# A change to a kernel

A Trainium2 kernel in raw Bass. Each change is traced through the code before it is run; then its result is given, and at the end why.

## The inputs

From the reference program:

~~~python
kernel_name = 'mk_audio_tower_d2_tok_audfeat512_r4_c654dd'
~~~

The reference program's inputs, by name, type and shape:

~~~text
x: float32 [16, 256, 64]
L0_tok_W: float32 [128, 320]
L0_tok_b: float32 [128]
L0_tok_gamma: float32 [128]
L0_tok_beta: float32 [128]
L0_attn_Wq: float32 [128, 128]
L0_attn_Wk: float32 [128, 128]
L0_attn_Wv: float32 [128, 128]
L0_attn_Wo: float32 [128, 128]
L0_attn_lq1: float32 [8]
L0_attn_lk1: float32 [8]
L0_attn_lq2: float32 [8]
L0_attn_lk2: float32 [8]
L0_attn_subln_w: float32 [16]
L0_attn_n1_w: float32 [128]
L0_attn_n1_b: float32 [128]
L0_attn_n2_w: float32 [128]
L0_attn_n2_b: float32 [128]
L0_attn_mln1_w: float32 [128]
L0_attn_mln1_b: float32 [128]
L0_attn_mW1: float32 [512, 128]
L0_attn_mb1: float32 [512]
L0_attn_mln2_w: float32 [512]
L0_attn_mln2_b: float32 [512]
L0_attn_mW2: float32 [128, 512]
L0_attn_mb2: float32 [128]
L0_ffn_ln1_g: float32 [128]
L0_ffn_ln1_b: float32 [128]
L0_ffn_wq: float32 [128, 128]
L0_ffn_wk: float32 [128, 128]
L0_ffn_wv: float32 [128, 128]
L0_ffn_wo: float32 [128, 128]
L0_ffn_ln2_g: float32 [128]
L0_ffn_ln2_b: float32 [128]
L0_ffn_wr: float32 [128, 64]
L0_ffn_w1: float32 [64, 128, 512]
L0_ffn_b1: float32 [64, 512]
L0_ffn_w2: float32 [64, 512, 128]
L0_ffn_b2: float32 [64, 128]
L1_attn_Wl: float32 [16, 128, 128]
L1_attn_bl: float32 [16, 128]
L1_attn_Wq: float32 [16, 128, 32]
L1_attn_Wk: float32 [16, 128, 32]
L1_attn_Wv: float32 [16, 128, 32]
L1_attn_Wo: float32 [128, 512]
L1_attn_bo: float32 [128]
L1_ffn_gate_w: float32 [128, 16]
L1_ffn_gate_b: float32 [16]
L1_ffn_w1: float32 [16, 128, 256]
L1_ffn_b1: float32 [16, 256]
L1_ffn_w2: float32 [16, 256, 128]
L1_ffn_b2: float32 [16, 128]
L1_ffn_gamma: float32 [16, 128]
L1_ffn_beta: float32 [16, 128]
~~~

## The kernel

This version passes the check below. Parts that the changes do not touch are left out, as marked.

~~~python
import numpy as np
import concourse.bass as bass
from concourse import mybir
from contextlib import ExitStack
F32 = mybir.dt.float32
U32 = mybir.dt.uint32
I32 = mybir.dt.int32
ALU = mybir.AluOpType
ACT = mybir.ActivationFunctionType
AX = mybir.AxisListType
P = 128
BATCH, FRAMES, CH = 16, 256, 64
CONTEXT = 5
SEQ = FRAMES - (CONTEXT - 1)
WIN = CONTEXT * CH
D = 128
TOK = SEQ // 2
TILES = 4
PAIR = TILES * TOK
ROUNDS = BATCH // 2
N_TOKENS = BATCH * SEQ
EPS = 1e-5
H0, HD0 = 16, 8
V0, VD0 = 8, 16
LAMBDA_INIT = 0.8 - 0.6 * float(np.exp(-0.3 * 0))
MLP = 512
H1, HD1 = 8, 16
E0, F0 = 64, 512
TOP = 2
CAP = 2 * (N_TOKENS * TOP // E0)
H2, HD2 = 16, 32
E1, F1 = 16, 256
EXPERTS_A_ROUND = 2
C_ROUNDS = E0 // EXPERTS_A_ROUND
DROPPED = 1 << 15
MASKED = -1e30
NC_F = MLP // P
ZERO_ROWS = 16
assert CAP == SEQ and LAMBDA_INIT > 0
PHASE_ROUNDS = {"S": 1, "A": ROUNDS, "B": ROUNDS, "C": C_ROUNDS, "D": ROUNDS}
class Signal:
    def __init__(self, sem, growth):
        self.sem, self.growth, self.start = sem, growth, {}
        total = 0
        for phase, rounds in PHASE_ROUNDS.items():
            self.start[phase] = total
            total += rounds * growth.get(phase, 0)
    def value(self, phase, i, n):
        base = self.start[phase] + n
        return i * self.growth.get(phase, 0) + base
def build(nc, T, out):
    with ExitStack() as ctx:
        build_in(nc, T, out, ctx)
def build_in(nc, T, out, ctx):
    def sb(name, shape, dt=F32):
        return ctx.enter_context(nc.sbuf_tensor(name, shape, dt))
    def part(of, at, shape):
        size = int(np.prod(shape[1:]))
        ap = of[0:shape[0], at:at + size]
        if len(shape) == 2:
            return ap
        names = "abc"[:len(shape) - 1]
        return ap.rearrange(f"p ({' '.join(names)}) -> p {' '.join(names)}", **dict(zip(names, shape[1:])))
    def parts(of, at, *shapes):
        found = []
        for shape in shapes:
            found.append(part(of, at, shape))
            at += int(np.prod(shape[1:]))
        assert at <= of.shape[1], at
        return found
    def signal(name, **growth):
        return Signal(ctx.enter_context(nc.semaphore(name)), growth)
    slot_x = nc.dram_tensor("slot_x", [E0 * CAP, D], F32, kind="Internal").ap()
    slot_y = nc.dram_tensor("slot_y", [E0 * CAP, D], F32, kind="Internal").ap()
    psS = [ctx.enter_context(nc.psum_tensor(f"psS{j}", [P, 512], F32)) for j in range(4)]
    psT = [ctx.enter_context(nc.psum_tensor(f"psT{j}", [P, 512], F32)) for j in range(2)]
    psO = ctx.enter_context(nc.psum_tensor("psO", [P, 512], F32))
    psG = ctx.enter_context(nc.psum_tensor("psG", [P, 512], F32))
    psPV = [psO, psG]
    LATE = 7232
    arena = sb("arena", [P, LATE + 2 * E1 * D])
    y_all = sb("y_all", [P, E1 * F1])
    ident = sb("ident", [P, P])
    before = sb("before", [P, P])
    ones = sb("ones", [P, P])
    frac = sb("frac", [P, P])
    causal = sb("causal", [TOK, TOK])
    eps_t = sb("eps_t", [P, 32])
    mhalf = sb("mhalf", [P, 32])
    iota_i = sb("iota_i", [P, E0], I32)
    iota_f = sb("iota_f", [P, E0])
    colv = {n: sb("c_" + n, [P, 1]) for n in
            ("L0_tok_b", "L0_tok_gamma", "L0_tok_beta", "L0_attn_n1_w", "L0_attn_n1_b", "L0_attn_mln1_w",
             "L0_attn_mln1_b", "L0_ffn_ln1_g", "L0_ffn_ln1_b", "sub_w", "sub_w8")}
    colc = {n: sb("k_" + n, [P, NC_F]) for n in ("L0_attn_mb1", "L0_attn_mln2_w", "L0_attn_mln2_b")}
    rowb = {n: sb("r_" + n, [TOK, T[n].shape[0]]) for n in
            ("L0_attn_n2_w", "L0_attn_n2_b", "L0_ffn_ln2_g", "L0_ffn_ln2_b", "L1_attn_bo", "L1_ffn_gate_b",
             "L0_attn_lq1", "L0_attn_lk1", "L0_attn_lq2", "L0_attn_lk2")}
    beta_e = sb("beta_e", [E1, D])
    zero_t, nat_tok, nat_q, nat_k, nat_v, nat_o, nat_m1, nat_m2, nat_fq, nat_fk, nat_b1, nat_bl, nat_wo1, nat_b11, \
        w2raw, w2w, b2m_row, mb2_row, qkv1 = parts(
            arena, 0, [126, ZERO_ROWS * D], [P, WIN], [P, P], [P, P], [P, P], [P, P], [P, NC_F, P], [P, MLP], [P, D],
            [P, D], [E0, F0], [H2, D], [P, H2 * HD2], [E1, F1], [P, NC_F, D], [P, NC_F, D], [1, D], [1, D],
            [P, 3, H2, HD2])
    nat = {"Wq": nat_q, "Wk": nat_k, "Wv": nat_v, "Wo": nat_o}
    wl = part(y_all, 0, [P, H2, D])
    gamma_b, b2_row1 = parts(arena, LATE, [TOK, E1, D], [1, E1, D])
    w_tok = sb("w_tok", [P, 3, D])
# ... lines 109 to 125 left out
    blt = sb("blt", [P, H2])
    wq2 = sb("wq2", [P, H2 * HD2])
    wk2 = sb("wk2", [P, H2 * HD2])
    wv2 = sb("wv2", [P, H2 * HD2])
    qb2 = sb("qb2", [P, 4])
    kb2 = sb("kb2", [P, 4])
    vb_row = sb("vb_row", [1, H2 * HD2])
    vb2 = sb("vb2", [TOK, H2 * HD2])
    wo2 = sb("wo2", [P, 4, D])
    gate_w = sb("gate_w", [P, E1])
# ... lines 136 to 147 left out
    slots_all = sb("slots_all", [TOK, ROUNDS * TILES * TOP], U32)
    hT = sb("hT", [P, PAIR])
    h = sb("h", [TOK, TILES, D])
    u = sb("u", [TOK, TILES, D])
    n_ = sb("n_", [TOK, TILES, D])
    m_ = sb("m_", [TOK, TILES, D])
    h1 = sb("h1", [TOK, TILES, D])
    xT = sb("xT", [P, PAIR])
    qT = sb("qT", [P, 4, PAIR])
    kT = sb("kT", [P, 4, PAIR])
    big, sq = qT, kT
    v17 = sb("v17", [TOK, TILES, 8, 17])
    nmax = sb("nmax", [TOK, 4, 2])
    prob = [sb(f"prob{j}", [TOK, 2, SEQ]) for j in range(2)]
    probT = [sb(f"probT{j}", [TOK, 2 * SEQ]) for j in range(2)]
    rden = sb("rden", [TOK, 2, 8])
    o_all = sb("o_all", [TOK, TILES, H2 * HD2])
    xw = o_all[:, :, 0:WIN]
    oc = sb("oc", [TOK, TILES * V0, VD0])
    ocs = sb("ocs", [TOK, TILES * V0, VD0])
    ms = sb("ms", [TOK, TILES * V0])
    ms1 = sb("ms1", [TOK, TILES * V0])
    ms2 = sb("ms2", [TOK, TILES * V0])
    ln_st = sb("ln_st", [TOK, TILES, 6])
    ln_mv = sb("ln_mv", [TOK, TILES, 2])
# ... lines 173 to 216 left out
    LN_B, LN_D = 7, 2
    FM_B, FM_D = 6, 2
    HEADS_B, HEADS_D = 2 * (H0 + H1), 2 * H2
    loaded = signal("loaded", S=0)
    loaded_e = signal("loaded_e", S=0)
    const_made = signal("const_made", S=0)
# ... lines 223 to 244 left out
    ln_eps = signal("ln_eps", B=LN_B, D=LN_D)
    ln_rstd = signal("ln_rstd", B=LN_B, D=LN_D)
    ln_out = signal("ln_out", B=LN_B, D=LN_D)
    fm_psum = signal("fm_psum", B=FM_B, D=FM_D)
    fm_ready = signal("fm_ready", B=FM_B, D=FM_D)
    q_psum = signal("q_psum", B=4 + 2, D=4)
    q_ready = signal("q_ready", B=4 + 2, D=4)
    k_psum = signal("k_psum", B=4 + 2, D=4)
    k_ready = signal("k_ready", B=4 + 2, D=4)
    v_psum = signal("v_psum", B=2, D=4)
    v_ready = signal("v_ready", B=2, D=4)
    scored = signal("scored", B=HEADS_B, D=HEADS_D)
    maxed = signal("maxed", B=HEADS_B, D=HEADS_D)
    probs = signal("probs", B=HEADS_B, D=HEADS_D)
    turned = signal("turned", B=HEADS_B, D=HEADS_D)
    taken = [signal(f"taken{j}", B=HEADS_B // 2, D=HEADS_D // 2) for j in range(2)]
    mixed = signal("mixed", B=HEADS_B, D=HEADS_D)
    recip = signal("recip", B=HEADS_B // 4, D=HEADS_D // 4)
    normed = signal("normed", B=HEADS_B // 4, D=HEADS_D // 4)
    chain = signal("chain", B=29, D=14)
    diff_ms = signal("diff_ms", B=1)
    diff_e = signal("diff_e", B=1)
    diff_r = signal("diff_r", B=1)
    diff_out = signal("diff_out", B=1)
    proj_psum = signal("proj_psum", B=2, D=1)
# ... lines 270 to 284 left out
    N = EXPERTS_A_ROUND
# ... lines 286 to 316 left out
    def hold(eng, sig, phase, i, n):
        eng.wait_ge(sig.sem, sig.value(phase, i, n))
    def hold_apart(eng, sig, phase, i, n):
        name = str(eng.engine)
        if name not in due:
            due[name] = eng.alloc_register(f"due_{len(due)}")
        eng.reg_mov(due[name], sig.value(phase, i, n))
        eng.wait_ge(ready.sem, 1)
        eng.wait_ge(sig.sem, due[name])
    def bc(ap, axis, shape):
        return ap.unsqueeze(axis).broadcast_to(shape)
    tile = lambda t: slice(t * TOK, (t + 1) * TOK)
    def column(name):
        return T[name].rearrange("(p o) -> p o", o=1)
# ... lines 331 to 356 left out
    ]
    def heads(ap, n, hd):
        return ap.rearrange("p (n d) -> p n d", d=hd)
    turns = [(nat_tok[:, 0:128], w_tok[:, 0, :], None), (nat_tok[:, 128:256], w_tok[:, 1, :], None),
             (nat_tok[:, 256:320], w_tok[0:64, 2, :], None)]
# ... lines 362 to 372 left out
    RING = 4
    N_TURNS = len(turns)
    STEP_MEAN, STEP_B2, STEP_B2B, STEP_QKV, STEP_QB, STEP_KB, STEP_VB, STEP_VBB = (
        N_TURNS + 1, N_TURNS + 2, N_TURNS + 3, N_TURNS + 4, N_TURNS + 4 + H2, N_TURNS + 5 + H2,
        N_TURNS + 6 + H2, N_TURNS + 7 + H2)
    def take_turned(eng, copy, phase, i, off, m, causal_):
        hold(eng, turned, phase, i, off + m + 1)
        if m >= 2:
            hold(eng, mixed, phase, i, off + m - 1)
        if causal_:
            copy(eng, probT[m % 2][:, 0:SEQ], psT[m % 2][0:TOK, 0:SEQ])
            copy(eng, probT[m % 2][:, SEQ + TOK:2 * SEQ], psT[m % 2][0:TOK, SEQ + TOK:2 * SEQ]).then_inc(taken[m % 2].sem, 1)
        else:
            copy(eng, probT[m % 2][:, :], psT[m % 2][0:TOK, 0:2 * SEQ]).then_inc(taken[m % 2].sem, 1)
    def gates(dve, v, phase, i, link):
        hold(dve, top_exp, phase, i, 1)
        link(phase, i, v.tensor_scalar(den[:, :], ex[:, :], 1.0, None, ALU.add))
        link(phase, i, v.reciprocal(gate[:, :, 0], den[:, :]))
        link(phase, i, v.tensor_tensor(gate[:, :, 1], ex[:, :], gate[:, :, 0], ALU.mult))
    CONSTS = 3 + 3 + 6 + 1 + 4 + 1
    CLEARS = E0 * CAP // (126 * ZERO_ROWS)
    block = ctx.enter_context(nc.Block())
    @block.sync
    def _(sp):
        for dst, src in loads:
            sp.dma_start(dst, src, allow_slow_non_contiguous=True).then_inc(loaded.sem, 16)
        sp.wait_ge(const_made.sem, CONSTS)
        rows = slot_x.rearrange("(n p r) d -> n p (r d)", p=126, r=ZERO_ROWS)
        for n in range(rows.shape[0]):
            sp.dma_start(rows[n], zero_t[:, :]).then_inc(cleared.sem, 16)
        with sp.Fori(0, ROUNDS) as i:
            hold_apart(sp, win_psum, "A", i, 0)
# ... lines 405 to 411 left out
        for dst, src in expert_loads:
            sp.dma_start(dst, src, allow_slow_non_contiguous=True).then_inc(loaded_e.sem, 16)
        with sp.Fori(0, C_ROUNDS) as i:
            for s in range(2):
# ... lines 416 to 427 left out
    def _(pool):
        g = nc.gpsimd
        g.memset(ident[:, :], 0.0).then_inc(const_made.sem, 1)
        g.memset(before[:, :], 1.0).then_inc(const_made.sem, 1)
        g.memset(causal[:, :], 0.0).then_inc(const_made.sem, 1)
        pool.wait_ge(const_made.sem, 3)
        g.affine_select(out=ident[:, :], in_=ident[:, :], compare_op=ALU.not_equal, fill=1.0, base=0,
                        pattern=[[-1, P]], channel_multiplier=1).then_inc(const_made.sem, 1)
        g.affine_select(out=before[:, :], in_=before[:, :], compare_op=ALU.is_gt, fill=0.0, base=0,
                        pattern=[[1, P]], channel_multiplier=-1).then_inc(const_made.sem, 1)
        g.affine_select(out=causal[:, :], in_=causal[:, :], compare_op=ALU.is_ge, fill=MASKED, base=0,
                        pattern=[[-1, TOK]], channel_multiplier=1).then_inc(const_made.sem, 1)
        g.memset(ones[:, :], 1.0).then_inc(const_made.sem, 1)
        g.memset(frac[:, :], 1.0 / MLP).then_inc(const_made.sem, 1)
        g.memset(eps_t[:, :], EPS).then_inc(const_made.sem, 1)
        g.memset(mhalf[:, :], -0.5).then_inc(const_made.sem, 1)
        g.memset(zero_t[:, :], 0.0).then_inc(const_made.sem, 1)
        g.memset(carry[:, :], 0.0).then_inc(const_made.sem, 1)
        g.iota(iota_i[:, :], pattern=[[1, E0]], base=0, channel_multiplier=0).then_inc(const_made.sem, 1)
        for w in (wq0, wk0, wq1, wk1):
            g.memset(w[:, :, :], 0.0).then_inc(const_made.sem, 1)
        g.memset(v17[:, :, :, VD0:VD0 + 1], 1.0).then_inc(const_made.sem, 1)
        pool.wait_ge(bn_link.sem, 1)
        g.tensor_tensor(bn_e[:, :], bn_mv[:, 1:2], eps_t[:, 0:1], ALU.add).then_inc(bn_pool.sem, 1)
        pool.wait_ge(bn_pool.sem, 1)
        g.tensor_tensor(bn_r[:, :], bn_e[:, :], mhalf[:, 0:1], ALU.pow).then_inc(bn_pool.sem, 1)
        def rstd(phase, i, k, n, src, e_sig, mid, r_sig, dst, given):
            hold_apart(pool, given, phase, i, k + 1)
            g.tensor_tensor(mid, src, eps_t[0:TOK, 0:n], ALU.add).then_inc(e_sig.sem, 1)
            hold_apart(pool, e_sig, phase, i, k + 1)
            g.tensor_tensor(dst, mid, mhalf[0:TOK, 0:n], ALU.pow).then_inc(r_sig.sem, 1)
        def norm(phase, i, k):
            rstd(phase, i, k, TILES, ln_mv[:, :, 1], ln_eps, ln_e[:, :], ln_rstd, ln_r[:, :], ln_aggr)
        with pool.Fori(0, ROUNDS) as i:
# ... lines 462 to 471 left out
            for t in range(TILES):
                for k in range(TOP):
                    c = t * TOP + k
                    g.indirect_dma_start(out=slot_x, out_offset=bass.IndirectOffsetOnAxis(ap=slot_u[:, c:c + 1], axis=0),
                                         in_=x2[:, t, :], in_offset=None, bounds_check=E0 * CAP - 1,
                                         oob_is_err=False).then_inc(scattered.sem, 16)
        with pool.Fori(0, C_ROUNDS) as i:
            for s in range(2):
# ... lines 480 to 484 left out
        with pool.Fori(0, ROUNDS) as i:
            hold_apart(pool, idx_ready, "D", i, 1)
            for c in range(TILES * TOP):
                g.indirect_dma_start(out=gy[:, c, :], out_offset=None, in_=slot_y,
                                     in_offset=bass.IndirectOffsetOnAxis(ap=slot_c[:, c:c + 1], axis=0),
                                     bounds_check=E0 * CAP - 1, oob_is_err=False).then_inc(gathered.sem, 16)
            norm("D", i, 0)
            norm("D", i, 1)
            def scale(e):
                s = e % 2
                rstd("D", i, e, TILES, e_mv[s][:, :, 1], me_e, e_e[:, :], me_r, e_r[:, :], me_var)
                hold_apart(pool, me_r, "D", i, e + 1)
                g.tensor_tensor(e_s[s][:, :], e_r[:, :], comb[:, :, e], ALU.mult).then_inc(me_scale.sem, 1)
            scale(0)
            for e in range(E1):
# ... lines 500 to 502 left out
                g.tensor_tensor(nrg[:, :, :], nrm[e % 2][:, :, :], bc(gamma_b[:, e, :], 1, [TOK, TILES, D]),
                                ALU.mult).then_inc(me_g.sem, 1)
                hold_apart(pool, me_g, "D", i, e + 1)
                g.tensor_tensor(acc[:, :, :], acc[:, :, :], nrg[:, :, :], ALU.add).then_inc(me_acc.sem, 1)
                hold_apart(pool, me_acc, "D", i, e + 1)
    @block.scalar
    def _(act):
# ... lines 510 to 517 left out
        def feature_major(phase, i, k, weight, bias):
            hold(act, fm_psum, phase, i, k + 1)
            more = {}
            if weight is not None:
                more["scale"] = weight[:, :]
            if bias is not None:
                more["bias"] = bias[:, :]
            a.activation(xT[:, :], psG[:, 0:PAIR], ACT.Identity, **more).then_inc(fm_ready.sem, 1)
        def queries(phase, i, k, groups, scale, bias):
            for g in range(groups):
                hold(act, q_psum, phase, i, k + g + 1)
                more = {"bias": bias[:, g:g + 1]} if bias is not None else {}
                a.activation(qT[:, g, :], psS[g][:, 0:PAIR], ACT.Identity, scale=scale, **more).then_inc(q_ready.sem, 1)
        def attention(phase, i, off, steps, causal_):
            for m in range(steps + 1):
                if m < steps:
                    hold(act, maxed, phase, i, off + m + 1)
                    if m >= 2:
                        hold(act, turned, phase, i, off + m - 1)
                    for t in range(2):
                        keys = TOK if causal_ and t == 0 else SEQ
                        last = a.activation(prob[m % 2][:, t, 0:keys], psS[m % 4][0:TOK, t * 256:t * 256 + keys],
                                            ACT.Exp, bias=nmax[:, m % 4, t:t + 1])
                    last.then_inc(probs.sem, 1)
                if m >= 1 and (m - 1) % 2 == 1:
                    take(act, phase, i, off, m - 1, causal_)
        def take_copy(eng, dst, src):
            return nc.scalar.copy(dst, src) if eng is act else nc.vector.tensor_copy(dst, src)
        def take(eng, phase, i, off, m, causal_):
            take_turned(eng, take_copy, phase, i, off, m, causal_)
        act.wait_ge(bn_ready.sem, 1)
# ... lines 549 to 579 left out
        with act.Fori(0, ROUNDS) as i:
            feature_major("D", i, 0, None, None)
            queries("D", i, 0, 4, 1.0, qb2)
            attention("D", i, 0, 2 * H2, True)
            for c in range(4):
                hold(act, cat_psum, "D", i, c + 1)
# ... lines 586 to 596 left out
                                 bias=b1e[:, c, e:e + 1]).then_inc(mu_act.sem, 1)
    @block.vector
    def _(dve):
        v = nc.vector
        count = [0]
        def step(ins):
            count[0] += 1
            ins.then_inc(dve_link.sem, 1)
            dve.wait_ge(dve_link.sem, count[0])
        dve.wait_ge(const_made.sem, CONSTS)
        dve.wait_ge(loaded.sem, 16 * len(loads))
        v.tensor_copy(iota_f[:, :], iota_i[:, :])
        v.memset(w2m[:, :, D:D + 1], 1.0 / MLP)
        v.tensor_scalar(colv["sub_w8"][:, :], colv["sub_w"][:, :], 1.0 - LAMBDA_INIT, None, ALU.mult)
        for w, src in ((wq1, nat_fq), (wk1, nat_fk)):
            v.tensor_copy(w[:, :, :].rearrange("p g (j s) -> p (g j) s", s=32)[:, :, 0:HD1], heads(src[:, :], H1, HD1))
        for j, (x, y) in enumerate((("lq1", "lk1"), ("lq2", "lk2"))):
            step(v.tensor_tensor(lam_t[:, j, :], rowb["L0_attn_" + x][:, :], rowb["L0_attn_" + y][:, :], ALU.mult))
        v.tensor_reduce(lam_s[:, :], lam_t[:, :, :], AX.X, ALU.add)
        for k, (src, dst, hd) in enumerate(turns):
            dve.wait_ge(prep_psum.sem, k + 1)
            rows, cols = src.shape[1], src.shape[0]
            ps = psS[k % RING][0:rows, 0:cols]
            v.tensor_copy(dst, ps if hd is None else heads(ps, cols // hd, hd)).then_inc(prep_done.sem, 1)
        dve.wait_ge(prep_done.sem, N_TURNS)
        for c in range(NC_F):
            last = v.tensor_scalar(w2w[:, c, :], w2raw[:, c, :], colc["L0_attn_mln2_w"][:, c:c + 1], None, ALU.mult)
        last.then_inc(prep_pool.sem, 1)
        dve.wait_ge(prep_psum.sem, STEP_MEAN)
# ... lines 626 to 630 left out
        v.tensor_copy(b2m[:, :], psS[2][0:TOK, 0:D]).then_inc(prep_done.sem, 1)
        for n in range(H2):
            dve.wait_ge(prep_psum.sem, STEP_QKV + n)
            for x, w in enumerate((wq2, wk2, wv2)):
                last = v.tensor_copy(w[:, n * HD2:(n + 1) * HD2], psS[n % RING][:, x * HD2:(x + 1) * HD2])
            last.then_inc(prep_done.sem, 1)
        for k, dst in ((STEP_QB, qb2), (STEP_KB, kb2)):
# ... lines 638 to 646 left out
        with dve.Fori(0, ROUNDS) as i:
            for c in range(3):
                rows = P if c < 2 else WIN - 2 * P
                hold(dve, win_psum, "A", i, c + 1)
                if c == 0:
                    hold(dve, conv_psum, "A", i, 0)
                v.tensor_copy(big[0:rows, c, :], psS[c][0:rows, 0:PAIR]).then_inc(win_T.sem, 1)
            hold_apart(dve, y_ready, "A", i, 1)
            v.bn_stats(y_stats[:, bass.ds(i * 6, 6)], y_all[:, bass.ds(i * PAIR, PAIR)]).then_inc(y_counted.sem, 1)
        dve.wait_ge(y_counted.sem, ROUNDS)
        v.bn_aggr(bn_mv[:, :], y_stats[:, :]).then_inc(bn_link.sem, 1)
        dve.wait_ge(bn_pool.sem, 2)
        v.tensor_tensor(bn_s[:, :], bn_r[:, :], colv["L0_tok_gamma"][:, :], ALU.mult).then_inc(bn_link.sem, 1)
        dve.wait_ge(bn_link.sem, 2)
        v.tensor_tensor(bn_m[:, :], bn_mv[:, 0:1], bn_s[:, :], ALU.mult).then_inc(bn_link.sem, 1)
        dve.wait_ge(bn_link.sem, 3)
        v.tensor_tensor(bn_c[:, :], colv["L0_tok_beta"][:, :], bn_m[:, :], ALU.subtract).then_inc(bn_ready.sem, 1)
        done = [0]
        def link(phase, i, ins):
            done[0] += 1
            ins.then_inc(chain.sem, 1)
            hold_apart(dve, chain, phase, i, done[0])
        def chain_ends(phase):
            assert done[0] == chain.growth[phase], (phase, done[0])
            done[0] = 0
        def norm(phase, i, k, src, dst):
            for t in range(TILES):
                last = v.bn_stats(ln_st[:, t, :], src[t])
            last.then_inc(ln_stats.sem, 1)
            hold_apart(dve, ln_stats, phase, i, k + 1)
            for t in range(TILES):
                last = v.bn_aggr(ln_mv[:, t, :], ln_st[:, t, :])
            last.then_inc(ln_aggr.sem, 1)
            hold(dve, ln_rstd, phase, i, k + 1)
            for t in range(TILES):
                last = v.tensor_scalar(dst[:, t, :], src[t], ln_mv[:, t, 0:1], ln_r[:, t:t + 1], ALU.subtract, ALU.mult)
            last.then_inc(ln_out.sem, 1)
            hold(dve, ln_out, phase, i, k + 1)
        def tiles(x):
            return [x[:, t, :] for t in range(TILES)]
        def keys(phase, i, k, groups, bias):
            for g in range(groups):
                hold(dve, k_psum, phase, i, k + g + 1)
                src = psS[g][:, 0:PAIR]
                ins = v.tensor_copy(kT[:, g, :], src) if bias is None else v.tensor_scalar(kT[:, g, :], src, bias[:, g:g + 1], None, ALU.add)
                ins.then_inc(k_ready.sem, 1)
        def attention(phase, i, off, H, vd, o, causal_):
            steps = 2 * H
            group0 = off // 4
            def maximum(m):
                hold(dve, scored, phase, i, off + m + 1)
                s = psS[m % 4]
                if causal_:
                    v.tensor_reduce(nmax[:, m % 4, 0:1], s[0:TOK, 0:TOK], AX.X, ALU.max, negate=True)
                    v.tensor_reduce(nmax[:, m % 4, 1:2], s[0:TOK, 256:256 + SEQ], AX.X, ALU.max, negate=True).then_inc(maxed.sem, 1)
                else:
                    v.tensor_reduce(nmax[:, m % 4, :], s[0:TOK, :].rearrange("p (t k) -> p t k", t=2)[:, :, 0:SEQ],
                                    AX.X, ALU.max, negate=True).then_inc(maxed.sem, 1)
            def divide(m):
                gr = m // 4
                hold(dve, mixed, phase, i, off + m + 1)
                ps = psPV[gr % 2][0:TOK, 0:8 * (vd + 1)].rearrange("p (n t d) -> p n t d", n=4, t=2)
                rd = rden[:, gr % 2, :].rearrange("p (n t) -> p n t", n=4)
                v.reciprocal(rd, ps[:, :, :, vd]).then_inc(recip.sem, 1)
                hold(dve, recip, phase, i, group0 + gr + 1)
                b, n0 = m // H, m % H - 3
                dst = o[:, 2 * b:2 * b + 2, n0 * vd:(n0 + 4) * vd].rearrange("p t (n d) -> p n t d", n=4)
                v.tensor_tensor(dst, ps[:, :, :, 0:vd], bc(rd, 3, [TOK, 4, 2, vd]), ALU.mult).then_inc(normed.sem, 1)
            maximum(0)
            maximum(1)
            for m in range(steps):
                if m + 2 < steps:
                    maximum(m + 2)
                if m % 2 == 0:
                    take_turned(dve, lambda eng, dst, src: v.tensor_copy(dst, src), phase, i, off, m, causal_)
                if m >= 1 and (m - 1) % 4 == 3:
                    divide(m - 1)
            divide(steps - 1)
        with dve.Fori(0, ROUNDS) as i:
            done[0] = 0
            hold(dve, h_psum, "B", i, 1)
            link("B", i, v.tensor_copy(h[:, :, :], psG[0:TOK, :].rearrange("p (t d) -> p t d", t=TILES)))
            norm("B", i, 0, tiles(h), u)
            norm("B", i, 1, tiles(u), n_)
            keys("B", i, 0, 4, None)
            hold(dve, v_psum, "B", i, 1)
            v.tensor_copy(v17[:, :, :, 0:VD0], psG[0:TOK, :].rearrange("p (t n d) -> p t n d", t=TILES, d=VD0)).then_inc(v_ready.sem, 1)
            o0 = o_all[:, :, 0:H0 * VD0]
            attention("B", i, 0, H0, VD0, o_all, False)
            hold(dve, normed, "B", i, 2 * H0 // 4)
            for t in range(TILES):
                pair = o_all[:, t, 0:H0 * VD0].rearrange("p (n two d) -> p n two d", two=2, d=VD0)
                last = v.scalar_tensor_tensor(oc[:, t * V0:(t + 1) * V0, :], pair[:, :, 1, :], neg_lam[:, :], pair[:, :, 0, :], ALU.mult, ALU.add)
            link("B", i, last)
            link("B", i, v.tensor_tensor(ocs[:, :, :], oc[:, :, :], oc[:, :, :], ALU.mult))
            link("B", i, v.tensor_reduce(ms[:, :], ocs[:, :, :], AX.X, ALU.add))
            v.tensor_scalar(ms1[:, :], ms[:, :], 1.0 / VD0, None, ALU.mult).then_inc(diff_ms.sem, 1)
            hold(dve, diff_r, "B", i, 1)
            v.tensor_tensor(n_[:, :, :].rearrange("p t (n d) -> p (t n) d", d=VD0), oc[:, :, :], bc(ms[:, :], 2, [TOK, TILES * V0, VD0]),
                            ALU.mult).then_inc(diff_out.sem, 1)
            hold(dve, proj_psum, "B", i, 1)
            norm("B", i, 2, [psS[0][0:TOK, t * D:(t + 1) * D] for t in range(TILES)], n_)
            row = lambda n: bc(rowb[n][:, :], 1, [TOK, TILES, D])
            link("B", i, v.tensor_tensor(n_[:, :, :], n_[:, :, :], row("L0_attn_n2_w"), ALU.mult))
            link("B", i, v.tensor_tensor(n_[:, :, :], n_[:, :, :], row("L0_attn_n2_b"), ALU.add))
            link("B", i, v.tensor_tensor(h1[:, :, :], n_[:, :, :], u[:, :, :], ALU.add))
            norm("B", i, 3, tiles(h1), n_)
            link("B", i, v.tensor_tensor(h[:, :, :], h[:, :, :], h1[:, :, :], ALU.add))
            link("B", i, v.tensor_tensor(h[:, :, :], h[:, :, :], bc(b2m[:, :], 1, [TOK, TILES, D]), ALU.add))
            for c in range(NC_F):
                hold(dve, up_act, "B", i, c + 1)
                v.tensor_tensor(sq[:, c, :], big[:, c, :], big[:, c, :], ALU.mult).then_inc(up_sq.sem, 1)
            hold(dve, down_psum, "B", i, 1)
            for j in range(2):
                last = v.tensor_copy(mm[:, 2 * j:2 * j + 2, :], psT[j][0:TOK, 0:2 * (D + 2)].rearrange("p (t d) -> p t d", t=2)[:, :, D:D + 2])
            link("B", i, last)
            link("B", i, v.tensor_tensor(mm2[:, :], mm[:, :, 0], mm[:, :, 0], ALU.mult))
            v.tensor_tensor(mm2[:, :], mm[:, :, 1], mm2[:, :], ALU.subtract).then_inc(down_var.sem, 1)
            hold(dve, down_r, "B", i, 1)
            for t in range(TILES):
                at = (t % 2) * (D + 2)
                last = v.scalar_tensor_tensor(h[:, t, :], psT[t // 2][0:TOK, at:at + D], ln_r[:, t:t + 1], h[:, t, :], ALU.mult, ALU.add)
            link("B", i, last)
            norm("B", i, 4, tiles(h), u)
            norm("B", i, 5, tiles(u), n_)
            keys("B", i, 4, 2, None)
            hold(dve, v_psum, "B", i, 2)
            v.tensor_copy(v17[:, :, :, 0:HD1], psG[0:TOK, :].rearrange("p (t n d) -> p t n d", t=TILES, d=HD1)).then_inc(v_ready.sem, 1)
            attention("B", i, 2 * H0, H1, HD1, n_, False)
            hold(dve, proj_psum, "B", i, 2)
            link("B", i, v.tensor_tensor(u[:, :, :], u[:, :, :], psS[0][0:TOK, :].rearrange("p (t d) -> p t d", t=TILES), ALU.add))
            norm("B", i, 6, tiles(u), n_)
            link("B", i, v.tensor_tensor(n_[:, :, :], n_[:, :, :], row("L0_ffn_ln2_g"), ALU.mult))
            hold(dve, scattered, "B", i, 0)
            v.tensor_tensor(x2[:, :, :], n_[:, :, :], row("L0_ffn_ln2_b"), ALU.add).then_inc(x2_ready.sem, 1)
            hold_apart(dve, x2_ready, "B", i, 1)
            v.tensor_tensor(hx_all[:, bass.ds(i * (TILES * D), TILES * D)], h[:, :, :].rearrange("p t d -> p (t d)"),
                            u[:, :, :].rearrange("p t d -> p (t d)"), ALU.add)
            hold(dve, route_psum, "B", i, 1)
            link("B", i, v.tensor_copy(lg[:, :, :], psS[1][0:TOK, 0:TILES * E0].rearrange("p (t e) -> p t e", t=TILES)))
            for t in range(TILES):
# ... lines 788 to 793 left out
            link("B", i, v.tensor_copy(ixf[:, :, :], ix[:, :, 0:TOP]))
            pairs = [TOK, TILES * TOP, E0]
            ix8 = ixf[:, :, :].rearrange("p t k -> p (t k)")
            link("B", i, v.tensor_tensor(hot[:, :, :, :].rearrange("p t k e -> p (t k) e"), bc(iota_f[0:TOK, :], 1, pairs), bc(ix8, 2, pairs), ALU.is_equal))
# ... lines 798 to 800 left out
            link("B", i, v.tensor_tensor(pos_e[:, :, :], psT[0][0:TOK, 0:TILES * E0].rearrange("p (t e) -> p t e", t=TILES),
                                         bc(carry[0:TOK, :], 1, [TOK, TILES, E0]), ALU.add))
            v.tensor_tensor(carry[:, :], carry[:, :], psT[1][0:TOK, 0:E0], ALU.add)
            link("B", i, v.tensor_tensor(pos_h[:, :, :, :], hot[:, :, :, :], bc(pos_e[:, :, :], 2, [TOK, TILES, TOP, E0]), ALU.mult))
            link("B", i, v.tensor_reduce(pos[:, :], pos_h[:, :, :, :].rearrange("p t k e -> p (t k) e"), AX.X, ALU.add))
            v.tensor_scalar(slot_l[:, :], ix8, float(CAP), float(CAP - 1), ALU.mult, ALU.add)
            v.tensor_scalar(keep[:, :], pos[:, :], float(CAP), None, ALU.is_lt)
            link("B", i, v.scalar_tensor_tensor(slot_f[:, :], ix8, float(CAP), pos[:, :], ALU.mult, ALU.add))
            link("B", i, v.tensor_scalar(drop_f[:, :], keep[:, :], -float(DROPPED), float(DROPPED), ALU.mult, ALU.add))
            link("B", i, v.tensor_tensor(slot_s[:, :], slot_f[:, :], drop_f[:, :], ALU.add))
            v.tensor_copy(slot_u[:, :], slot_s[:, :]).then_inc(slots_ready.sem, 1)
            link("B", i, v.tensor_tensor(slot_l[:, :], slot_f[:, :], slot_l[:, :], ALU.min))
            v.tensor_copy(slots_all[:, bass.ds(i * (TILES * TOP), TILES * TOP)], slot_l[:, :])
            v.tensor_tensor(gates_all[:, bass.ds(i * (TILES * TOP), TILES * TOP)], gate[:, :, :].rearrange("p t k -> p (t k)"),
                            keep[:, :], ALU.mult).then_inc(round_done.sem, 1)
            chain_ends("B")
        with dve.Fori(0, C_ROUNDS) as i:
# ... lines 818 to 820 left out
            for s in range(2):
                hold(dve, ed_psum[s], "C", i, 1)
                hold(dve, ye_out[s], "C", i, 0)
                v.tensor_copy(ye[s][:, :, :], psT[s][0:TOK, 0:2 * D].rearrange("p (t d) -> p t d", t=2)).then_inc(ye_ready.sem, 1)
        v.memset(v33[:, :, :, HD2:HD2 + 1], 1.0)
        with dve.Fori(0, ROUNDS) as i:
            hold_apart(dve, round_done, "D", i, 0)
            v.tensor_copy(slot_c[:, :], slots_all[:, bass.ds(i * (TILES * TOP), TILES * TOP)]).then_inc(idx_ready.sem, 1)
            v.tensor_copy(gate_c[:, :], gates_all[:, bass.ds(i * (TILES * TOP), TILES * TOP)])
            link("D", i, v.tensor_copy(h[:, :, :].rearrange("p t d -> p (t d)"), hx_all[:, bass.ds(i * (TILES * D), TILES * D)]))
            hold(dve, gathered, "D", i, 16 * TILES * TOP)
            for k in range(TOP):
                for t in range(TILES):
                    c = t * TOP + k
                    last = v.scalar_tensor_tensor(h[:, t, :], gy[:, c, :], gate_c[:, c:c + 1], h[:, t, :], ALU.mult, ALU.add)
                link("D", i, last)
            norm("D", i, 0, tiles(h), u)
            keys("D", i, 0, 4, kb2)
            for t in range(TILES):
                hold(dve, v_psum, "D", i, t + 1)
                v.tensor_tensor(v33[:, t, :, 0:HD2], [psT[0], psT[1], psO, psG][t][0:TOK, :].rearrange("p (n d) -> p n d", d=HD2),
                                vb2[:, :].rearrange("p (n d) -> p n d", d=HD2), ALU.add).then_inc(v_ready.sem, 1)
            attention("D", i, 0, H2, HD2, o_all, True)
            hold(dve, proj_psum, "D", i, 1)
            link("D", i, v.tensor_tensor(h[:, :, :], h[:, :, :], psG[0:TOK, :].rearrange("p (t d) -> p t d", t=TILES), ALU.add))
            link("D", i, v.tensor_tensor(h[:, :, :], h[:, :, :], bc(rowb["L1_attn_bo"][:, :], 1, [TOK, TILES, D]), ALU.add))
            norm("D", i, 1, tiles(h), u)
            hold(dve, gate_psum, "D", i, 1)
            link("D", i, v.tensor_tensor(s16[:, :, :], psT[0][0:TOK, 0:TILES * E1].rearrange("p (t e) -> p t e", t=TILES),
                                         bc(rowb["L1_ffn_gate_b"][:, :], 1, [TOK, TILES, E1]), ALU.add))
            for t in range(TILES):
                last = v.max(mx[:, t, :], s16[:, t, :])
            link("D", i, last)
            v.tensor_tensor(dlt[:, :], mx[:, :, 1], mx[:, :, 0], ALU.subtract).then_inc(top_diff.sem, 1)
            for t in range(TILES):
                last = v.max_index(ix[:, t, :], mx[:, t, :], s16[:, t, :])
            link("D", i, last)
            link("D", i, v.tensor_copy(ixf[:, :, :], ix[:, :, 0:TOP]))
            pairs = [TOK, TILES * TOP, E1]
            link("D", i, v.tensor_tensor(hot1[:, :, :, :].rearrange("p t k e -> p (t k) e"), bc(iota_f[0:TOK, 0:E1], 1, pairs),
                                         bc(ixf[:, :, :].rearrange("p t k -> p (t k)"), 2, pairs), ALU.is_equal))
            gates(dve, v, "D", i, link)
            link("D", i, v.tensor_tensor(comb2[:, :, :, :].rearrange("p t k e -> p (t k) e"), hot1[:, :, :, :].rearrange("p t k e -> p (t k) e"),
                                         bc(gate[:, :, :].rearrange("p t k -> p (t k)"), 2, pairs), ALU.mult))
            v.tensor_tensor(comb[:, :, :], comb2[:, :, 0, :], comb2[:, :, 1, :], ALU.add).then_inc(comb_ready.sem, 1)
            hold(dve, combT_psum, "D", i, 1)
# ... lines 867 to 870 left out
            def stats(e):
                s = e % 2
                if e >= 2:
                    hold(dve, me_scale, "D", i, e - 1)
                hold(dve, md_psum, "D", i, e + 1)
                for t in range(TILES):
                    last = v.bn_stats(e_st[s][:, t, :], psT[s][0:TOK, t * D:(t + 1) * D])
                last.then_inc(me_stats.sem, 1)
                hold_apart(dve, me_stats, "D", i, e + 1)
                for t in range(TILES):
                    last = v.bn_aggr(e_mv[s][:, t, :], e_st[s][:, t, :])
                last.then_inc(me_var.sem, 1)
# ... lines 883 to 898 left out
    def _(pe):
        mmul = nc.tensor.matmul
        pe.wait_ge(const_made.sem, CONSTS)
        pe.wait_ge(loaded.sem, 16 * len(loads))
        for k, (src, dst, hd) in enumerate(turns):
            rows, cols = src.shape[1], src.shape[0]
            if k >= RING:
                pe.wait_ge(prep_done.sem, k - RING + 1)
            nc.tensor.transpose(psS[k % RING][0:rows, 0:cols], src, ident[0:cols, 0:cols]).then_inc(prep_psum.sem, 1)
        pe.wait_ge(prep_done.sem, N_TURNS)
        pe.wait_ge(prep_pool.sem, 1)
# ... lines 910 to 915 left out
        pe.wait_ge(prep_done.sem, STEP_B2)
        mmul(psS[2][0:TOK, 0:D], ones[0:1, 0:TOK], b2m_row[:, :], start=True, stop=True).then_inc(prep_psum.sem, 1)
        for n in range(H2):
            pe.wait_ge(prep_done.sem, max(STEP_B2B, STEP_QKV + n - RING))
# ... lines 920 to 930 left out
        pe.wait_ge(prep_done.sem, STEP_VB)
        mmul(psG[0:TOK, :], ones[0:1, 0:TOK], vb_row[:, :], start=True, stop=True).then_inc(prep_psum.sem, 1)
        pe.wait_ge(ready.sem, 1)
        with pe.Fori(0, ROUNDS) as i:
            hold(pe, win_in, "A", i, 16 * TILES)
            hold(pe, win_T, "A", i, 0)
            for c in range(3):
                cols = P if c < 2 else WIN - 2 * P
                for t in range(TILES):
                    last = nc.tensor.transpose(psS[c][0:cols, tile(t)], xw[:, t, c * P:c * P + cols], ident[0:TOK, 0:TOK])
                last.then_inc(win_psum.sem, 1)
            hold(pe, win_T, "A", i, 3)
            hold(pe, y_ready, "A", i, 0)
            for c in range(3):
                rows = P if c < 2 else WIN - 2 * P
                last = mmul(psG[:, 0:PAIR], w_tok[0:rows, c, :], big[0:rows, c, :], start=c == 0, stop=c == 2)
            last.then_inc(conv_psum.sem, 1)
        def turn_to_features(phase, i, src):
            for t in range(TILES):
                last = nc.tensor.transpose(psG[:, tile(t)], src[:, t, :], ident[0:TOK, 0:TOK])
            last.then_inc(fm_psum.sem, 1)
        def project(phase, i, k, groups, wq, wk, v_tiles):
            for g in range(groups):
                mmul(psS[g][:, 0:PAIR], wq[g], xT[:, :], start=True, stop=True).then_inc(q_psum.sem, 1)
            v_tiles()
            for g in range(groups):
                hold(pe, q_ready, phase, i, k + g + 1)
                mmul(psS[g][:, 0:PAIR], wk[g], xT[:, :], start=True, stop=True).then_inc(k_psum.sem, 1)
        def attention(phase, i, off, H, hd, vd, v_of, causal_, heads_a_value):
            steps = 2 * H
            def scores(m):
                b, n = m // H, m % H
                j, g = n % 4, n // 4
                rows = slice(32 * j, 32 * j + hd)
                if m >= 4:
                    hold(pe, probs, phase, i, off + m - 3)
                for t in range(2):
                    keys = TOK if causal_ and t == 0 else SEQ
                    at = t * 256
                    last = mmul(psS[j][0:TOK, at:at + keys], qT[rows, g, tile(2 * b + t)], kT[rows, g, b * SEQ:b * SEQ + keys],
                                start=True, stop=not causal_)
                    if causal_:
                        last = mmul(psS[j][0:TOK, at + t * TOK:at + (t + 1) * TOK], ident[0:TOK, 0:TOK], causal[:, :], start=False, stop=True)
                last.then_inc(scored.sem, 1)
            def turn(m):
                hold(pe, probs, phase, i, off + m + 1)
                if m >= 2:
                    hold(pe, taken[m % 2], phase, i, (off + m) // 2)
                for c in range(2):
                    for t in range(2):
                        if causal_ and t < c:
                            continue
                        last = nc.tensor.transpose(psT[m % 2][0:TOK, c * SEQ + t * TOK:c * SEQ + (t + 1) * TOK],
                                                   prob[m % 2][:, t, c * TOK:(c + 1) * TOK], ident[0:TOK, 0:TOK])
                last.then_inc(turned.sem, 1)
            def mix(m):
                b, n = m // H, m % H
                hold(pe, taken[m % 2], phase, i, (off + m) // 2 + 1)
                if m % 4 == 0 and m >= 8:
                    hold(pe, normed, phase, i, (off + m) // 4 - 1)
                for t in range(2):
                    last_c = 0 if causal_ and t == 0 else 1
                    at = ((n % 4) * 2 + t) * (vd + 1)
                    for c in range(last_c + 1):
                        last = mmul(psPV[(m // 4) % 2][0:TOK, at:at + vd + 1], probT[m % 2][:, c * SEQ + t * TOK:c * SEQ + (t + 1) * TOK],
                                    v_of(2 * b + c, n // heads_a_value), start=c == 0, stop=c == last_c)
                last.then_inc(mixed.sem, 1)
            for m in range(3):
                scores(m)
            for m in range(steps):
                if m + 3 < steps:
                    scores(m + 3)
                turn(m)
                if m:
                    mix(m - 1)
            mix(steps - 1)
        def v_small(phase, i, k, w):
            for t in range(TILES):
                last = mmul(psG[0:TOK, t * D:(t + 1) * D], xT[:, tile(t)], w[:, :], start=True, stop=True)
            last.then_inc(v_psum.sem, 1)
        def out_projection(w):
            for t in range(TILES):
                last = mmul(psS[0][0:TOK, t * D:(t + 1) * D], xT[:, tile(t)], w[:, :], start=True, stop=True)
            last.then_inc(proj_psum.sem, 1)
        with pe.Fori(0, ROUNDS) as i:
# ... lines 1016 to 1034 left out
            for c in range(NC_F):
                mmul(psS[c][:, 0:PAIR], w1m[:, c * P:(c + 1) * P], xT[:, :], start=True, stop=True).then_inc(up_psum.sem, 1)
            hold(pe, up_act, "B", i, NC_F)
            for t in range(TILES):
# ... lines 1039 to 1073 left out
            def rows_to_features(s):
                hold(pe, ew_in[s], "C", i, 16 * 4)
                hold(pe, xe_T, "C", i, s)
                for t in range(2):
                    last = nc.tensor.transpose(psG[:, s * 256 + t * TOK:s * 256 + (t + 1) * TOK], xe[s][:, t, :], ident[0:TOK, 0:TOK])
                last.then_inc(xe_psum.sem, 1)
            def up(s):
                hold(pe, xe_T, "C", i, s + 1)
                hold(pe, eu_act, "C", i, 2 * s)
                for c in range(NC_F):
                    last = mmul(psS[2 * s + c // 2][:, (c % 2) * 256:(c % 2) * 256 + CAP], we1[s][:, c * P:(c + 1) * P], xeT[s][:, :],
                                start=True, stop=True)
                    if c % 2:
                        last.then_inc(eu_psum.sem, 1)
            def down(s):
                hold(pe, eu_act, "C", i, 2 * s + 2)
                hold(pe, ye_ready, "C", i, s)
                for t in range(2):
                    for c in range(NC_F):
                        mmul(psT[s][0:TOK, t * D:(t + 1) * D], he[s][:, c, tile(t)], we2[s][:, c, :], start=c == 0, stop=False)
                    last = mmul(psT[s][0:TOK, t * D:(t + 1) * D], ones[0:1, 0:TOK], be2[s][:, :], start=False, stop=True)
                last.then_inc(ed_psum[s].sem, 1)
# ... lines 1096 to 1102 left out
        with pe.Fori(0, ROUNDS) as i:
# ... lines 1104 to 1107 left out
            def v_wide():
                for t, ps in enumerate((psT[0], psT[1], psO, psG)):
                    mmul(ps[0:TOK, :], xT[:, tile(t)], wv2[:, :], start=True, stop=True).then_inc(v_psum.sem, 1)
            project("D", i, 0, 4, [wq2[:, g * P:(g + 1) * P] for g in range(4)], [wk2[:, g * P:(g + 1) * P] for g in range(4)], v_wide)
            hold(pe, k_ready, "D", i, 4)
# ... lines 1113 to 1138 left out
            def up(e):
                s = e % 2
                for c in range(2):
                    if e >= 2:
                        hold(pe, mu_act, "D", i, 2 * (e - 2) + c + 1)
                    mmul(psS[2 * s + c][:, 0:PAIR], w1e[:, e, c * P:(c + 1) * P], xT[:, :], start=True, stop=True).then_inc(mu_psum.sem, 1)
            def down(e):
                s = e % 2
                hold(pe, mu_act, "D", i, 2 * e + 2)
                if e >= 2:
                    hold(pe, me_norm, "D", i, e - 1)
                for t in range(TILES):
                    for c in range(2):
                        mmul(psT[s][0:TOK, t * D:(t + 1) * D], hm[s][:, c, tile(t)], w2e[:, e, c, :], start=c == 0, stop=False)
                    last = mmul(psT[s][0:TOK, t * D:(t + 1) * D], ones[0:1, 0:TOK], b2_row1[:, e, :], start=False, stop=True)
                last.then_inc(md_psum.sem, 1)
# ... lines 1155 to 1159 left out
_OUT = (BATCH, SEQ, D)
def kernel(**inputs):
# ... lines 1162 to 1167 left out
    for name, value in inputs.items():
        a = _np.ascontiguousarray(value)
        arrays["in_" + name] = a
        handles[name] = nc.dram_tensor("in_" + name, a.shape, _mybir.dt.from_np(a.dtype), kind="ExternalInput").ap()
    result = nc.dram_tensor("result", _OUT, _mybir.dt.float32, kind="ExternalOutput").ap()
# ... lines 1173 to 1176 left out
~~~

## The check

Each version is built for the chip and then run in the instruction-level simulator with its race detector on. The run must end, and the outputs must be finite and agree with the reference within bounds. A version can fail by a data race, a semaphore race, a deadlock, NaN or inf, wrong values, a read of memory that it has not written, or a refusal by the build. The simulator fills memory that was never written with NaN and refuses most reads of bytes that still belong to an earlier tile.

## Change 1, to the kernel above

~~~diff
--- before.py
+++ after.py
@@ -3,6 +3,7 @@
 from concourse import mybir
 from contextlib import ExitStack
 F32 = mybir.dt.float32
+BF16 = mybir.dt.bfloat16
 U32 = mybir.dt.uint32
 I32 = mybir.dt.int32
 ALU = mybir.AluOpType
@@ -85,6 +86,8 @@
     ones = sb("ones", [P, P])
     frac = sb("frac", [P, P])
     causal = sb("causal", [TOK, TOK])
+    causal_h = sb("causal_h", [TOK, TOK], BF16)
+    ident_h = sb("ident_h", [P, P], BF16)
     eps_t = sb("eps_t", [P, 32])
     mhalf = sb("mhalf", [P, 32])
     iota_i = sb("iota_i", [P, E0], I32)
@@ -157,6 +160,8 @@
     kT = sb("kT", [P, 4, PAIR])
     big, sq = qT, kT
     v17 = sb("v17", [TOK, TILES, 8, 17])
+    head_rows = sb("head_rows", [P, 4])
+    k_head = [sb(f"k_head{j}", [P, SEQ]) for j in range(4)]
     nmax = sb("nmax", [TOK, 4, 2])
     prob = [sb(f"prob{j}", [TOK, 2, SEQ]) for j in range(2)]
     probT = [sb(f"probT{j}", [TOK, 2 * SEQ]) for j in range(2)]
@@ -254,6 +259,7 @@
     v_psum = signal("v_psum", B=2, D=4)
     v_ready = signal("v_ready", B=2, D=4)
     scored = signal("scored", B=HEADS_B, D=HEADS_D)
+    k_masked = signal("k_masked", B=HEADS_B, D=HEADS_D)
     maxed = signal("maxed", B=HEADS_B, D=HEADS_D)
     probs = signal("probs", B=HEADS_B, D=HEADS_D)
     turned = signal("turned", B=HEADS_B, D=HEADS_D)
@@ -389,7 +395,7 @@
         link(phase, i, v.tensor_scalar(den[:, :], ex[:, :], 1.0, None, ALU.add))
         link(phase, i, v.reciprocal(gate[:, :, 0], den[:, :]))
         link(phase, i, v.tensor_tensor(gate[:, :, 1], ex[:, :], gate[:, :, 0], ALU.mult))
-    CONSTS = 3 + 3 + 6 + 1 + 4 + 1
+    CONSTS = 3 + 3 + 6 + 5 + 1 + 4 + 1
     CLEARS = E0 * CAP // (126 * ZERO_ROWS)
     block = ctx.enter_context(nc.Block())
     @block.sync
@@ -438,6 +444,9 @@
         g.affine_select(out=causal[:, :], in_=causal[:, :], compare_op=ALU.is_ge, fill=MASKED, base=0,
                         pattern=[[-1, TOK]], channel_multiplier=1).then_inc(const_made.sem, 1)
         g.memset(ones[:, :], 1.0).then_inc(const_made.sem, 1)
+        g.memset(head_rows[:, :], 0.0).then_inc(const_made.sem, 1)
+        for j in range(4):
+            g.memset(head_rows[32 * j:32 * j + 32, j:j + 1], 1.0).then_inc(const_made.sem, 1)
         g.memset(frac[:, :], 1.0 / MLP).then_inc(const_made.sem, 1)
         g.memset(eps_t[:, :], EPS).then_inc(const_made.sem, 1)
         g.memset(mhalf[:, :], -0.5).then_inc(const_made.sem, 1)
@@ -606,6 +615,8 @@
         dve.wait_ge(const_made.sem, CONSTS)
         dve.wait_ge(loaded.sem, 16 * len(loads))
         v.tensor_copy(iota_f[:, :], iota_i[:, :])
+        v.tensor_copy(ident_h[:, :], ident[:, :])
+        v.tensor_copy(causal_h[:, :], causal[:, :])
         v.memset(w2m[:, :, D:D + 1], 1.0 / MLP)
         v.tensor_scalar(colv["sub_w8"][:, :], colv["sub_w"][:, :], 1.0 - LAMBDA_INIT, None, ALU.mult)
         for w, src in ((wq1, nat_fq), (wk1, nat_fk)):
@@ -690,9 +701,15 @@
                 src = psS[g][:, 0:PAIR]
                 ins = v.tensor_copy(kT[:, g, :], src) if bias is None else v.tensor_scalar(kT[:, g, :], src, bias[:, g:g + 1], None, ALU.add)
                 ins.then_inc(k_ready.sem, 1)
-        def attention(phase, i, off, H, vd, o, causal_):
+        def attention(phase, i, off, H, vd, o, causal_, k_ready_n):
             steps = 2 * H
             group0 = off // 4
+            def mask(m):
+                b, n = m // H, m % H
+                if m >= 4:
+                    hold(dve, scored, phase, i, off + m - 3)
+                v.tensor_scalar(k_head[m % 4][:, :], kT[:, n // 4, b * SEQ:(b + 1) * SEQ], head_rows[:, n % 4:n % 4 + 1], None,
+                                ALU.mult).then_inc(k_masked.sem, 1)
             def maximum(m):
                 hold(dve, scored, phase, i, off + m + 1)
                 s = psS[m % 4]
@@ -712,9 +729,14 @@
                 b, n0 = m // H, m % H - 3
                 dst = o[:, 2 * b:2 * b + 2, n0 * vd:(n0 + 4) * vd].rearrange("p t (n d) -> p n t d", n=4)
                 v.tensor_tensor(dst, ps[:, :, :, 0:vd], bc(rd, 3, [TOK, 4, 2, vd]), ALU.mult).then_inc(normed.sem, 1)
+            hold(dve, k_ready, phase, i, k_ready_n)
+            for m in range(4):
+                mask(m)
             maximum(0)
             maximum(1)
             for m in range(steps):
+                if m + 4 < steps:
+                    mask(m + 4)
                 if m + 2 < steps:
                     maximum(m + 2)
                 if m % 2 == 0:
@@ -732,7 +754,7 @@
             hold(dve, v_psum, "B", i, 1)
             v.tensor_copy(v17[:, :, :, 0:VD0], psG[0:TOK, :].rearrange("p (t n d) -> p t n d", t=TILES, d=VD0)).then_inc(v_ready.sem, 1)
             o0 = o_all[:, :, 0:H0 * VD0]
-            attention("B", i, 0, H0, VD0, o_all, False)
+            attention("B", i, 0, H0, VD0, o_all, False, 4)
             hold(dve, normed, "B", i, 2 * H0 // 4)
             for t in range(TILES):
                 pair = o_all[:, t, 0:H0 * VD0].rearrange("p (n two d) -> p n two d", two=2, d=VD0)
@@ -772,7 +794,7 @@
             keys("B", i, 4, 2, None)
             hold(dve, v_psum, "B", i, 2)
             v.tensor_copy(v17[:, :, :, 0:HD1], psG[0:TOK, :].rearrange("p (t n d) -> p t n d", t=TILES, d=HD1)).then_inc(v_ready.sem, 1)
-            attention("B", i, 2 * H0, H1, HD1, n_, False)
+            attention("B", i, 2 * H0, H1, HD1, n_, False, 6)
             hold(dve, proj_psum, "B", i, 2)
             link("B", i, v.tensor_tensor(u[:, :, :], u[:, :, :], psS[0][0:TOK, :].rearrange("p (t d) -> p t d", t=TILES), ALU.add))
             norm("B", i, 6, tiles(u), n_)
@@ -840,7 +862,7 @@
                 hold(dve, v_psum, "D", i, t + 1)
                 v.tensor_tensor(v33[:, t, :, 0:HD2], [psT[0], psT[1], psO, psG][t][0:TOK, :].rearrange("p (n d) -> p n d", d=HD2),
                                 vb2[:, :].rearrange("p (n d) -> p n d", d=HD2), ALU.add).then_inc(v_ready.sem, 1)
-            attention("D", i, 0, H2, HD2, o_all, True)
+            attention("D", i, 0, H2, HD2, o_all, True, 4)
             hold(dve, proj_psum, "D", i, 1)
             link("D", i, v.tensor_tensor(h[:, :, :], h[:, :, :], psG[0:TOK, :].rearrange("p (t d) -> p t d", t=TILES), ALU.add))
             link("D", i, v.tensor_tensor(h[:, :, :], h[:, :, :], bc(rowb["L1_attn_bo"][:, :], 1, [TOK, TILES, D]), ALU.add))
@@ -961,16 +983,16 @@
             def scores(m):
                 b, n = m // H, m % H
                 j, g = n % 4, n // 4
-                rows = slice(32 * j, 32 * j + hd)
+                hold(pe, k_masked, phase, i, off + m + 1)
                 if m >= 4:
                     hold(pe, probs, phase, i, off + m - 3)
                 for t in range(2):
                     keys = TOK if causal_ and t == 0 else SEQ
                     at = t * 256
-                    last = mmul(psS[j][0:TOK, at:at + keys], qT[rows, g, tile(2 * b + t)], kT[rows, g, b * SEQ:b * SEQ + keys],
+                    last = mmul(psS[j][0:TOK, at:at + keys], qT[:, g, tile(2 * b + t)], k_head[m % 4][:, 0:keys],
                                 start=True, stop=not causal_)
                     if causal_:
-                        last = mmul(psS[j][0:TOK, at + t * TOK:at + (t + 1) * TOK], ident[0:TOK, 0:TOK], causal[:, :], start=False, stop=True)
+                        last = mmul(psS[j][0:TOK, at + t * TOK:at + (t + 1) * TOK], ident_h[0:TOK, 0:TOK], causal_h[:, :], start=False, stop=True)
                 last.then_inc(scored.sem, 1)
             def turn(m):
                 hold(pe, probs, phase, i, off + m + 1)
~~~

### Trace

1. The hunks in order.
 - A `BF16` name is added.
 - `causal_h` [126,126] and `ident_h` [128,128] are added in bf16 SBUF.
 - `head_rows` [128,4] and four `k_head` [128,252] are added in fp32.
 - Semaphore `k_masked` grows like `scored`.
 - `CONSTS` rises by 5.
 - Pool gets five memsets of `head_rows`.
 - DVE gets two casts in the prologue.
 - DVE `attention` gets `k_ready_n`, `mask`, a k_ready wait, four leading masks and one mask per trip.
 - Three calls pass 4, 6 and 4.
 - PE `scores` waits on `k_masked`, reads all 128 rows of qT and `k_head[m % 4]`, and uses the bf16 pair for the causal add.

2. Does `CONSTS` match? The Pool increments are:
 - 3 memsets and 3 selects;
 - ones, frac, eps_t, mhalf, zero_t, carry (6);
 - iota (1), four weights (4), v17 (1).
 The old sum is 18. The new memsets add 1+4 = 5, giving 23, and `3 + 3 + 6 + 5 + 1 + 4 + 1` is 23. The intermediate wait for 3 precedes the new memsets, so it still counts only the first three instructions.

3. `head_rows` contents: column j is 1 on partitions 32j..32j+31 and 0 elsewhere. The starts are 0, 32, 64 and 96, each with 32 partitions, so every range is inside the tensor. The first reader is DVE `mask`, behind `dve.wait_ge(const_made.sem, CONSTS)`, when all five have finished.

4. Are the overlapping Pool writes ordered? `g.memset(head_rows[:, :], 0.0)` is followed by `g.memset(head_rows[32 * j:..., j:j + 1], 1.0)` with no wait. The Trainium skill's GPSIMD page says consecutive Pool instructions are no barrier between cores, but core k serves partitions 16k..16k+15 of every instruction and starts the next after finishing its own share. Each overlapping byte is therefore written twice by the same core, in order: 0, then 1. The stale case that page warns of needs a read of another core's partitions, and there is no read here. The chip-side value is right. Whether the race detector accepts a same-queue write after write without a semaphore is not shown by any printed line; this remains a residual risk.

5. bf16 constants. `v.tensor_copy(ident_h, ident)` and `v.tensor_copy(causal_h, causal)` come after the CONSTS wait and are SBUF to SBUF. The first PE reader is phase D, after `prep_done` waits whose increments come from later DVE instructions. That queue is strict FIFO, and the code's own `last.then_inc` groups rest on the same order. 0 and 1 are exact; -1e30 has fp32's exponent range, so it rounds slightly and stays finite. exp(-1e30 - max) remains 0.

6. Is the mixed group legal? The fp32 matmul has `start=True, stop=False`; the bf16 one has `start=False, stop=True`, with both of its operands bf16. The output is fp32 PSUM in the same bank. The first matmul set the written bits over `at:at+keys`. For t=0 the mask covers columns 0..125 of 126 keys; for t=1 it covers 256+126..256+251 of 252 keys. The second therefore accumulates everywhere. Starting t=1 clears the bank's bits but not t=0's data, which is already complete. No partial sum is lost.

7. Are the 128-row products equal to the old ones? `k_head[m % 4]` is kT group n//4 times the column for n%4, so rows outside 32j..32j+31 become 0. Old rows were 32j..32j+hd. With hd=8 or 16, the rows hd..31 are padding. `wq0, wk0, wq1, wk1` are zeroed by Pool, and the printed fills of wq1/wk1 touch only `[:, :, 0:HD1]` of each 32. The wq0/wk0 destinations in `turns` are partly left out; the printed zero memsets cover their padding. In D, hd=32 has no padding. Zero times qT needs finite qT: `a.activation(qT[:, g, :], ...)` writes all 128 partitions and 504 columns from a full matmul, so no NaN enters.

8. Indices. SEQ=252, PAIR=504. Head m=0 takes kT columns 0..251, and m=H takes 252..503. The final D mask is m=31: b=1, n=15, group 3, column 3, buffer 3. In PE, m%4 equals n%4 because H is 16 or 8, a multiple of 4. The causal t=0 read uses `k_head[..][:, 0:126]`, the same first 126 keys as before.

9. kT before mask. `keys("B", i, 0, 4)` increments k_ready to 4 in the round; the call passes 4. `keys("B", i, 4, 2)` brings it to 6; the call passes 6. D makes 4 and passes 4. `hold(dve, k_ready, phase, i, k_ready_n)` waits for the completed copies, so the same-engine read after write that the VectorE page calls unsafe is fenced. The PSUM banks psS are freed as before, since D visibly keeps `hold(pe, k_ready, "D", i, 4)`.

10. `k_head` reuse. mask(4) waits `scored >= base+off+1`, so scores(0) has finished reading buffer 0. mask(m) waits off+m-3, the count after scores(m-4). At the last m=31 this is 28, scores(27) complete. For the next attention, masks 0..3 have no scored wait; DVE has already passed `maximum(steps-1)`, which held scored at off+steps. All four buffers are therefore released. The B growth is 2*(16+8)=48: the first attention uses 0..31, the second 32..47.

11. PE side: `hold(pe, k_masked, phase, i, off + m + 1)`. mask(0) yields off+1 and opens scores(0). Increments per B round are 32+16=48, and per D round 32, matching `HEADS_B` and `HEADS_D`. The starts carry correctly into D.

12. Is there a cycle?
 - DVE makes masks 0..3 before `maximum(0)`; PE does scores 0,1,2 and then 3.
 - At DVE m=0, mask(4) needs scores(0), already seen by maximum(0).
 - PE scores(4), in its trip 1, needs k_masked off+5 and probs off+1.
 - In middle trip m=10, mask(14) needs scores(10), seen by maximum(10) two trips earlier.
 - The last mask(steps-1) is in trip steps-5 and needs scores(steps-5).
 Every new DVE wait on `scored` is weaker than one already passed, and mask(m+3) is issued in trip m-1, before take_turned in that trip. PE scores(m+3) in trip m needs nothing later. The wait for PE `turn(m)` follows `scores(m+3)` in PE order, so DVE's take at m needs mask(m+3), already issued. No cycle closes.

13. Writes of kT after masking: `sq` and the next `keys` are DVE writes. All masks are complete by then, since each scored wait implies the preceding k_masked wait. PE no longer reads kT for scores, so that hazard only shrinks.

14. Operand rules and space. `mask` has one SBUF tensor input and a [P,1] fp32 pointer, both starting at partition 0. Growth is 252+256+16+4032 = 4556 bytes per partition; the full total cannot be formed because declarations are left out. One more semaphore is small against the 256 on the core, of which some are reserved.

15. Weighing. Waits, counts, indices and values all close. The riskiest new access is the reuse of `k_head[m % 4]`, closed by `hold(dve, scored, phase, i, off + m - 3)`. The remaining doubts are the unfenced `head_rows` overwrite, as a possible detector complaint, and the unseen space total. The forecast is a pass; if it fails, a data race at `head_rows` is the likeliest first.

Verdict before the run: it passes the check (chance of passing: 76 in 100).

### Result

The version failed with a data race.

~~~text
RaceCondition: Single-core race (core 0)
WRITE(head_rows) without proper synchronization with prior op WRITE(head_rows) which is Pool instruction #13, but this WRITE is only synchronized with Pool instructions through #7.
Prior Instruction I-248 :  PL Memset out=[dt.float32@head_rows_set:[[4, 128], [1, 4]]] mode=Const constant=0  update:S[const_made]++1
Current Instruction I-249 :  PL Memset out=[dt.float32@head_rows_set:[[4, 32], [1, 1]]] mode=Const constant=1065353216  update:S[const_made]++1
~~~

## Trying a fix

Steps 4 and 15 found this pair: #13, I-248, zeroes `head_rows` over 128 partitions, and I-249 writes column 0 while synchronized only through #7. A Pool wait for 8 on `const_made`, counting 3 + 3 earlier instructions, `ones` and the zeroing, must separate them.

~~~diff
--- before.py
+++ after.py
@@ -446,4 +446,5 @@
         g.memset(ones[:, :], 1.0).then_inc(const_made.sem, 1)
         g.memset(head_rows[:, :], 0.0).then_inc(const_made.sem, 1)
+        pool.wait_ge(const_made.sem, 8)
         for j in range(4):
             g.memset(head_rows[32 * j:32 * j + 32, j:j + 1], 1.0).then_inc(const_made.sem, 1)
~~~

The wait counts exactly the eight Pool increments before it, so the zeroing has finished before any column is written. The four column writes touch disjoint partitions, and later increments follow the wait on Pool. `CONSTS` stays 23. What remains is a fault the early race hid, in `k_head` reuse, `k_masked` or the mixed fp32 and bf16 group; the printed counts close for all three, so a pass is likely. Chance of passing: 86 in 100.

The patched version failed with a data race.

~~~text
RaceCondition: Serialization hazard (Pool instruction with Q7 core 0 writing SBUF partitions 32-47 then Pool instruction with Q7 core 2 writing SBUF partitions 32-47): the earlier instruction is Pool instruction #15 and engine Pool is only synchronized with Pool instructions through #13 when the current instruction issues; two Q7 cores both reading, or both writing, the same 16 SBUF partitions at the same time can corrupt data and hang the Pool engine (seen on trn2 hardware). Make the Pool engine wait for the earlier instruction's completion before it issues the current one.
Earlier instruction:
I-251 :  PL Memset out=[dt.float32@head_rows_set+129:[[4, 32], [1, 1]]] mode=Const constant=1065353216  update:S[const_made]++1
Current instruction:
I-254 :  PL Memset out=[dt.float32@frac_set:[[128, 128], [1, 128]]] mode=Const constant=989855744  update:S[const_made]++1
~~~

### A second try, on top of the first

The first fault is gone: the wait for 8 synchronizes Pool through #13, the zeroing. A fault it hid now shows. The earlier instruction, #15 (I-251), writes `head_rows` from offset 129, which is partition 32 column 1. Q7 cores are counted from the operand's start partition, so core 0 serves partitions 32-47 there. The current instruction, I-254, fills `frac` from partition 0, so core 2 serves 32-47, and no wait separates the two. The `for j in range(4)` loop set it off; starts 64 and 96 have the same conflict with `frac`. A repair must finish all column writes before the next full-height write. The loop brings the count from 8 to 12. Inside the loop the ranges are disjoint. The other printed Pool compute operands start at partition 0.

~~~diff
--- before.py
+++ after.py
@@ -449,4 +449,5 @@
         for j in range(4):
             g.memset(head_rows[32 * j:32 * j + 32, j:j + 1], 1.0).then_inc(const_made.sem, 1)
+        pool.wait_ge(const_made.sem, 12)
         g.memset(frac[:, :], 1.0 / MLP).then_inc(const_made.sem, 1)
         g.memset(eps_t[:, :], EPS).then_inc(const_made.sem, 1)
~~~

A wait for 12 needs every increment issued so far, so all four column writes are complete before `frac` starts, and the wait for 8 keeps guarding the step from full height to columns. Both counts can be reached, later increments follow the waits on Pool, and `CONSTS` stays 23. The risk left is a later fault still hidden in `k_head`, `k_masked` or the bf16 causal add; their printed waits close. Chance of passing: 87 in 100.

The patched version passed the check.

The run confirms both waits together, and with them that `k_head`, `k_masked` and the bf16 causal add pass the check; the patched version was not run on a chip. The patch cures both faults, keeps the whole change and gives up only Pool overlap at two points of the prologue. The first try's "What remains is a fault the early race hid, in `k_head` reuse" was false: the hidden one was `head_rows` against `frac`.

## Why change 1 failed

Two rules decide. Overlapping Pool writes need a wait or an explicit drain between them even on one queue, as the first message shows; the Trainium skill's GPSIMD page says consecutive Pool instructions are no barrier between cores. Two cores must not both write, or both read, the same 16 partitions at once, whatever the tensor, as the second shows. Before the change neither arose here: these Pool constants were written from partition 0, and the rewritten ones had `pool.wait_ge(const_made.sem, 3)`.

A chip can be harmed (not run): for j=1 to 3 the late zero can erase the 1.0, and the second message names corrupt data and a hung Pool engine.

The trace in hindsight. Step 4 went wrong. It quoted the exact pair and said "Each overlapping byte is therefore written twice by the same core, in order". It assumed that the map 16k to 16k+15 holds for any operand, though the cores are counted from the operand's start partition. The slice `head_rows[32 * j:32 * j + 32, j:j + 1]` starts at 32, 64 or 96 for three of the four memsets. It also narrowed the hazard to reads, left the checker's rule as a "residual risk", and never compared the column memsets with the `frac` memset after them, which shares no byte but does share partitions.

The printed code already showed the custom: `pool.wait_ge(const_made.sem, 3)` stands between the first memsets and the `affine_select` calls that rewrite `ident`, `before` and `causal`. The contents that step 3 gives for `head_rows` are not assured either: `CONSTS` proves that all five memsets have finished, as the step says, but not which write landed last. Step 15 did name `head_rows` as the likeliest failure, but ranked it below a pass. Its "Waits, counts, indices and values all close" was false for the waits, and it called the reuse of `k_head[m % 4]` the riskiest access, though the patched version passed with that reuse unchanged. The counts of step 2 and the 4556 bytes of step 14 recount correctly.

To carry over. When a change fills a Pool buffer and then overwrites part of it, look for a wait on the first write's completion between them. Count the Q7 cores from each operand's own start partition before calling two writes same-core. Compare writes with writes and reads with reads in this way for every later Pool compute instruction that no wait separates from the first, even on another tensor.
